# A change to a kernel

A Trainium2 kernel in Tile. Each change is traced through the code before it is run; then its result is given, and at the end why.

## The inputs

The reference program's inputs, by name, type and shape:

~~~text
x: float32 [32, 128, 512]
ctx_2048: float32 [32, 128, 512]
mask_Bx1xSxS2_ff0: float32 [32, 1, 128, 128]
L0_xattn_Wq: float32 [512, 512]
L0_xattn_bq: float32 [512]
L0_xattn_Wk: float32 [512, 128]
L0_xattn_bk: float32 [128]
L0_xattn_Wv: float32 [512, 128]
L0_xattn_bv: float32 [128]
L0_xattn_Wo: float32 [512, 512]
L0_xattn_bo: float32 [512]
L0_xattn_gamma: float32 [512]
L0_xattn_beta: float32 [512]
L1_xattn_ln1_w: float32 [512]
L1_xattn_ln1_b: float32 [512]
L1_xattn_ln2_w: float32 [512]
L1_xattn_ln2_b: float32 [512]
L1_xattn_maa_x: float32 [512]
L1_xattn_maa_w1: float32 [512, 160]
L1_xattn_maa_w2: float32 [5, 32, 512]
L1_xattn_maa_stack: float32 [5, 512]
L1_xattn_time_decay: float32 [512]
L1_xattn_decay_w1: float32 [512, 64]
L1_xattn_decay_w2: float32 [64, 512]
L1_xattn_faaaa: float32 [32, 16]
L1_xattn_Wr: float32 [512, 512]
L1_xattn_Wk: float32 [512, 512]
L1_xattn_Wv: float32 [512, 512]
L1_xattn_Wg: float32 [512, 512]
L1_xattn_Wo: float32 [512, 512]
L1_xattn_gn_w: float32 [512]
L1_xattn_gn_b: float32 [512]
L1_xattn_ffn_maa_k: float32 [512]
L1_xattn_ffn_maa_r: float32 [512]
L1_xattn_ffn_Wk: float32 [512, 512]
L1_xattn_ffn_Wr: float32 [512, 512]
L1_xattn_ffn_Wv: float32 [512, 512]
~~~

## The kernel

This version passes the check below. Parts that the changes do not touch are left out, as marked.

~~~python
from contextlib import ExitStack
from functools import partial
import concourse.bass as bass
import concourse.tile as tile
from concourse import mybir
from concourse._compat import with_exitstack
F32 = mybir.dt.float32
AF = mybir.ActivationFunctionType
ALU = mybir.AluOpType
AX = mybir.AxisListType
P = 128
B = 32
T = 128
E = 512
KC = E // P
G = 2
N = G * T
NG = B // G
S = 16
HC = P // S
DQ = 4
(BQ, LN1W, LN1B, LN2W, LN2B, MAAX, MS0, MS1, MS2, MS3, MS4, TD, U, GNW, GNB, FMK, FMR) = range(17)
NV = 17
@with_exitstack
def xattn_rwkv_kernel(
    ctx: ExitStack,
    tc: tile.TileContext,
    x: bass.AP,
    ctxT: bass.AP,
    prev: bass.AP,
    s0: bass.AP,
    mask: bass.AP,
    Wq: bass.AP,
    Wk: bass.AP,
    Wv: bass.AP,
    Wo0: bass.AP,
    bk: bass.AP,
    bv: bass.AP,
    rows: bass.AP,
    cols: bass.AP,
    maa_w1: bass.AP,
    maa_w2: bass.AP,
    decay_w1: bass.AP,
    decay_w2: bass.AP,
    WrT: bass.AP,
    WkT: bass.AP,
    WvT: bass.AP,
    WgT: bass.AP,
    WoT: bass.AP,
    fWkT: bass.AP,
    fWrT: bass.AP,
    fWvT: bass.AP,
    consts: bass.AP,
    evens: bass.AP,
    out: bass.AP,
):
    nc = tc.nc
    PSUM = bass.MemoryType.PSUM
    cp = ctx.enter_context(tc.tile_pool(name="cp", bufs=1))
    dram = ctx.enter_context(tc.tile_pool(name="dram", bufs=1, space=bass.MemoryType.DRAM))
    ident_t = cp.tile([P, P], F32, name="ident")
    col = cp.tile([P, NV, KC], F32, name="col")
    eps = cp.tile([P, 2], F32, name="eps")
    prevT = cp.tile([P, KC, B, 2], F32, name="prevT")
    nc.sync.dma_start(ident_t, consts[:, 35, :])
# ... lines 66 to 71 stand in the diff
        eng.dma_start(t, w.rearrange("(c p) m -> p c m", p=P))
        return t
    x1d = [dram.tile([T, E], F32, name=f"x1d_{b}") for b in range(B)]
    def layer_norm(pool, src, name, which):
        st = pool.tile([P, nc.vector.BN_STATS_DIM], F32, tag="ln_st", name=f"st_{name}")
        mv = pool.tile([P, nc.vector.BN_AGGR_DIM], F32, tag="ln_mv", name=f"mv_{name}")
        sd = pool.tile([P, 2], F32, tag="ln_sd", name=f"sd_{name}")
        nc.vector.bn_stats(st, src)
        nc.vector.bn_aggr(mv, st)
        nc.scalar.activation(sd[:, 0:1], mv[:, 1:2], AF.Sqrt, bias=eps[:, which : which + 1])
        nc.vector.reciprocal(sd[:, 1:2], sd[:, 0:1])
        z = pool.tile([P, E], F32, tag="z", name=f"z_{name}")
        nc.vector.tensor_scalar(z, src, mv[:, 0:1], sd[:, 1:2], ALU.subtract, ALU.mult)
        return z
    with ExitStack() as sa:
        wa = sa.enter_context(tc.tile_pool(name="wa", bufs=1))
        p1 = sa.enter_context(tc.tile_pool(name="a1", bufs=1))
        p2 = sa.enter_context(tc.tile_pool(name="a2", bufs=2))
        p3 = sa.enter_context(tc.tile_pool(name="a3", bufs=3))
        p4 = sa.enter_context(tc.tile_pool(name="a4", bufs=4))
        ps_sc = sa.enter_context(tc.tile_pool(name="ps_sc", bufs=2, space=PSUM))
        ps_tr = sa.enter_context(tc.tile_pool(name="ps_tr", bufs=2, space=PSUM))
        ps_g = sa.enter_context(tc.tile_pool(name="ps_g", bufs=2, space=PSUM))
        def load_group(gr):
            xs, ms = [], []
            c_sb = p2.tile([P, KC, G, T], F32, tag="ctxT", name=f"ctxT_{gr}")
            for b in range(G):
                x_sb = p4.tile([T, E], F32, tag="x", name=f"x_{gr}_{b}")
                nc.sync.dma_start(x_sb, x[gr * G + b])
                xs.append(x_sb)
                nc.sync.dma_start(
                    c_sb[:, :, b, :], ctxT[gr * G + b].rearrange("(c p) s -> p c s", p=P)
                )
                m_sb = p4.tile([T, T], F32, tag="mask", name=f"mask_{gr}_{b}")
                nc.sync.dma_start(m_sb, mask[gr * G + b])
                ms.append(m_sb)
            return xs, c_sb, ms
        nxt = load_group(0)
        wq = load_w(Wq, E, "wq", wa, nc.scalar)
        wk = load_w(Wk, P, "wk", wa, nc.sync)
        wv = load_w(Wv, P, "wv", wa, nc.sync)
        wo = load_w(Wo0, E, "wo", wa, nc.scalar)
        bk_sb = wa.tile([P, 1], F32, name="bk_sb")
        nc.sync.dma_start(bk_sb, bk)
        ev = wa.tile([P, 2], F32, name="ev")
        nc.sync.dma_start(ev, evens)
        bv_bc = wa.tile([P, P], F32, name="bv_bc")
        nc.sync.dma_start(bv_bc, bv.broadcast_to([P, P]))
        row_bc = wa.tile([P, 3, E], F32, name="row_bc")
        for i in range(3):
            nc.sync.dma_start(row_bc[:, i, :], rows[i : i + 1, :].broadcast_to([P, E]))
        prev_sb = wa.tile([2 * B, E], F32, name="prev_sb")
        nc.sync.dma_start(prev_sb, prev)
        for c in range(KC):
            pt = ps_g.tile([P, E], F32, tag="g", name=f"pprev_{c}")
            nc.tensor.transpose(pt[:, : 2 * B], prev_sb[:, c * P : (c + 1) * P], ident[: 2 * B, : 2 * B])
            nc.vector.tensor_copy(prevT[:, c].rearrange("p b r -> p (b r)"), pt[:, : 2 * B])
        for gr in range(NG):
            xs, c_sb, ms = nxt
            if gr + 1 < NG:
                nxt = load_group(gr + 1)
            xT = p2.tile([P, KC, G, T], F32, tag="xT", name=f"xT_{gr}")
            for b in range(G):
                pt = ps_tr.tile([P, KC, T], F32, tag="tr", name=f"pxT_{gr}_{b}")
                for c in range(KC):
                    nc.tensor.transpose(pt[:, c, :], xs[b][:, c * P : (c + 1) * P], ident)
                nc.scalar.copy(xT[:, :, b, :], pt)
            qT = p2.tile([P, 4, G, T], F32, tag="qT", name=f"qT_{gr}")
            for g in range(4):
                pq = ps_g.tile([P, E], F32, tag="g", name=f"pq_{gr}_{g}")
                for c in range(KC):
                    nc.tensor.matmul(
                        pq[:, :N],
                        wq[:, c, g * P : (g + 1) * P],
                        xT[:, c].rearrange("p b t -> p (b t)"),
                        start=(c == 0),
                        stop=(c == KC - 1),
                    )
                nc.vector.tensor_scalar(
                    qT[:, g].rearrange("p b t -> p (b t)"), pq[:, :N], col[:, BQ, g : g + 1], 0.25, ALU.add, ALU.mult
# ... lines 152 to 154 left out
            for c in range(KC):
                nc.tensor.matmul(
                    pk[:, :N],
# ... lines 158 to 162 left out
            for eo in range(2):
                nc.vector.tensor_scalar(
                    kT[:, :, eo, :],
                    pk[:, :N].rearrange("p (b t) -> p b t", b=G),
                    bk_sb,
                    ev[:, eo : eo + 1],
                    ALU.add,
                    ALU.mult,
                )
            v_sb = p2.tile([T, G, P], F32, tag="v", name=f"v_{gr}")
            for b in range(G):
                pv = ps_g.tile([P, E], F32, tag="g", name=f"pv_{gr}_{b}")
                for c in range(KC):
                    nc.tensor.matmul(
                        pv[:, :P], c_sb[:, c, b, :], wv[:, c, :], start=(c == 0), stop=(c == KC - 1)
                    )
                nc.vector.tensor_add(v_sb[:, b, :], pv[:, :P], bv_bc)
            def weigh(b, o_sb, j, n, pr, rs):
                pT = p2.tile([T, 8, T], F32, tag="pT", name=f"pT_{n}")
                for hh in range(2):
                    pt = ps_tr.tile([P, KC, T], F32, tag="tr", name=f"ppT_{n}_{hh}")
                    for i in range(4):
                        nc.tensor.transpose(pt[:, i, :], pr[:, 4 * hh + i, :], ident)
                    nc.vector.tensor_copy(pT[:, 4 * hh : 4 * hh + 4, :], pt)
                po = ps_g.tile([P, E], F32, tag="g", name=f"po_{n}")
                for h in range(8):
                    kv = 2 * j + h % 2
                    nc.tensor.matmul(
                        po[:, h * S : (h + 1) * S],
                        pT[:, h, :],
                        v_sb[:, b, kv * S : (kv + 1) * S],
                        start=True,
                        stop=True,
                    )
                nc.vector.tensor_tensor(
                    o_sb[:, :, j],
                    po[:, :P].rearrange("p (g e d) -> p g e d", g=4, e=2),
                    rs.rearrange("p (g e) -> p g e", g=4).unsqueeze(3).broadcast_to([T, 4, 2, S]),
                    ALU.mult,
                )
            for b in range(G):
                o_sb = p2.tile([T, 4, 4, 2, S], F32, tag="o", name=f"o_{gr}_{b}")
                units = []
                for j in range(4):
                    n = f"{gr}_{b}_{j}"
                    sc = ps_sc.tile([T, 4, 2, T], F32, tag="sc", name=f"psc_{n}")
                    for g in range(4):
                        nc.tensor.matmul(
                            sc[:, g].rearrange("p e s -> p (e s)"),
                            qT[32 * j : 32 * j + 32, g, b, :],
                            kT[32 * j : 32 * j + 32, b].rearrange("p e s -> p (e s)"),
                            start=True,
                            stop=True,
                        )
                    pr = p3.tile([T, 8, T], F32, tag="pr", name=f"pr_{n}")
                    nc.vector.tensor_tensor(
                        pr,
                        sc.rearrange("p g e s -> p (g e) s"),
                        ms[b].unsqueeze(1).broadcast_to([T, 8, T]),
                        ALU.add,
                    )
                    mx = p3.tile([T, 8], F32, tag="mx", name=f"mx_{n}")
                    nc.vector.tensor_reduce(mx, pr, AX.X, ALU.max)
                    nmx = p3.tile([T, 8], F32, tag="nmx", name=f"nmx_{n}")
                    nc.vector.tensor_scalar_mul(nmx, mx, -1.0)
                    sm = p3.tile([T, 8], F32, tag="sm", name=f"sm_{n}")
                    for h in range(8):
                        nc.scalar.activation(
                            pr[:, h, :], pr[:, h, :], AF.Exp, bias=nmx[:, h : h + 1], accum_out=sm[:, h : h + 1]
                        )
                    rs = p3.tile([T, 8], F32, tag="rs", name=f"rs_{n}")
                    nc.vector.reciprocal(rs, sm)
                    units.append((j, n, pr, rs))
                    if j > 0:
                        weigh(b, o_sb, *units[j - 1])
                weigh(b, o_sb, *units[3])
                n = f"{gr}_{b}"
                oT = p2.tile([P, KC, T], F32, tag="oT", name=f"oT_{n}")
                pt = ps_tr.tile([P, KC, T], F32, tag="tr", name=f"poT_{n}")
                for g in range(4):
                    nc.tensor.transpose(pt[:, g, :], o_sb[:, g].rearrange("p j e d -> p (j e d)"), ident)
                nc.scalar.copy(oT, pt)
                pw = ps_g.tile([P, E], F32, tag="g", name=f"pw_{n}")
                for g in range(4):
                    nc.tensor.matmul(pw, oT[:, g, :], wo[:, g, :], start=(g == 0), stop=(g == 3))
                xb = p2.tile([T, E], F32, tag="xb", name=f"xb_{n}")
                nc.gpsimd.tensor_add(xb, xs[b], row_bc[:, 0, :])
                nc.vector.tensor_add(xb, pw, xb)
                z = layer_norm(p2, xb, f"a_{n}", 0)
                nc.gpsimd.tensor_mul(z, z, row_bc[:, 1, :])
                nc.gpsimd.tensor_add(z, z, row_bc[:, 2, :])
                nc.sync.dma_start(x1d[gr * G + b], z)
            if gr == 0:
# ... lines 256 to 266 stand in the diff
                for d in range(S):
                    nc.scalar.dma_start(
                        wo1[d * HC : (d + 1) * HC], WoT.rearrange("(c h d) m -> d h c m", h=HC, d=S)[d]
                    )
                wv1 = cp.tile([P, KC, E], F32, name="wv1")
                wg1 = cp.tile([P, KC, E], F32, name="wg1")
                for src, dst, n in ((WvT, wv1, "v"), (WgT, wg1, "g")):
                    for half in range(2):
                        tmp = p2.tile([P, 2, E], F32, tag="wtmp", name=f"wtmp_{n}{half}")
                        nc.scalar.dma_start(
                            tmp, src.rearrange("(c p) m -> p c m", p=P)[:, 2 * half : 2 * half + 2, :]
                        )
                        for c in range(2):
                            nc.gpsimd.tensor_copy(
                                dst[:, 2 * half + c].rearrange("p (c d h) -> p c d h", d=S, h=HC),
                                tmp[:, c].rearrange("p (c h d) -> p c d h", h=HC, d=S),
                            )
# ... lines 284 to 289 stand in the diff
                for d in range(S):
                    at = slice(d * HC, (d + 1) * HC)
                    by_d = consts.rearrange("(h d) n m -> d h n m", d=S)[d]
                    nc.scalar.dma_start(take[at], by_d[:, d // 4 * 4 : d // 4 * 4 + 4, :])
                    nc.scalar.dma_start(rows3[at], by_d[:, 32:35, :])
                    nc.scalar.dma_start(
                        gcol[at], cols.rearrange("(h d) v c -> d h v c", d=S)[d][:, GNW : GNB + 1, :]
                    )
                same_t = p1.tile([P, P], F32, name="same")
                nc.scalar.dma_start(same_t, consts[:, 33, :])
                heads8 = same_t.rearrange("p (h d) -> p h d", d=S)[:, :, 0]
                give = cp.tile([P, DQ, DQ, HC], F32, name="give")
                nc.vector.memset(give, 0.0)
                for dd in range(DQ):
                    nc.vector.tensor_copy(give[:, dd, dd, :], heads8)
                share = cp.tile([P, S, HC], F32, name="share")
                nc.vector.tensor_copy(share, heads8.unsqueeze(1).broadcast_to([P, S, HC]))
                centre = cp.tile([P, S, HC], F32, name="centre")
                nc.vector.tensor_copy(centre, rows3[:, 0].rearrange("p (h d) -> p d h", d=S))
                mean = cp.tile([P, 32], F32, name="mean")
                nc.vector.memset(mean, 0.0)
                nc.vector.tensor_copy(mean[:, 0:HC], rows3[:, 2].rearrange("p (h d) -> p h d", d=S)[:, :, 0])
                back_n = p1.tile([P, P], F32, name="back_n")
                nc.vector.memset(back_n, 0.0)
                for c in range(KC):
                    nc.scalar.dma_start(
                        back_n[32 * c : 32 * c + HC], consts.rearrange("(h d) n m -> d h n m", d=S)[0][:, 33, :]
                    )
                back = cp.tile([P, S, HC], F32, name="back")
                nc.vector.tensor_copy(back, back_n.rearrange("p (h d) -> p d h", d=S))
    q1 = ctx.enter_context(tc.tile_pool(name="b1", bufs=1))
# ... lines 321 to 331 stand in the diff
        vx.append(q1.tile([P, KC, G, T + 1], F32, name=f"vx{i}"))
        w4s.append(q1.tile([P, DQ, G, T], F32, name=f"w4{i}"))
# ... lines 334 to 354 stand in the diff
            pt = ps.tile([P, E], F32, tag="g", name=f"pxn{which}_{gr}_{c}")
            for b in range(G):
                nc.tensor.transpose(pt[:, b * T : (b + 1) * T], zs[b][:, c * P : (c + 1) * P], ident)
            nc.scalar.activation(
                xn[:, c, :, 1:],
                pt[:, :N].rearrange("p (b t) -> p b t", b=G),
                AF.Identity,
                bias=col[:, bcol, c : c + 1],
                scale=col[:, wcol, c : c + 1],
            )
        sx = q2.tile([P, KC, G, T], F32, tag="sx", name=f"sx{which}_{gr}")
        nc.vector.tensor_sub(
            sx.rearrange("p c b t -> p (c b) t"),
            xn[:, :, :, 0:T].rearrange("p c b t -> p (c b) t"),
# ... lines 369 to 399 stand in the diff
            for kc in range(KC):
# ... lines 401 to 443 stand in the diff
            for c2 in range(0, KC, 2):
                pps = {}
                for i in ids:
                    pps[i] = ps.tile([P, E], F32, tag="g", name=f"px5_{gr}_{i}_{c2}")
# ... lines 448 to 500 stand in the diff
            ruk = q2.tile([P, G, T], F32, tag="ruk", name=f"ruk_{n}")
            nc.vector.scalar_tensor_tensor(ruk, r, col[:, U, c : c + 1], k[:, :, 1:], ALU.mult, ALU.mult)
# ... lines 503 to 578 stand in the diff
    c = np.zeros((P, 36, P), np.float32)
    for d in range(S):
        c[:, d, :] = head * (at[:, None] == d)
        c[:, 16 + d, :] = head * ((at[None, :] == d) - 1.0 / S)
    c[:, 32, :] = np.eye(P) - head / S
    c[:, 33, :] = head
    c[:, 34, :] = head / S
    c[:, 35, :] = np.eye(P)
    even = (np.arange(P) // S) % 2 == 0
    return c, np.stack([even, ~even], 1).astype(np.float32)
def kernel(**inputs):
    import numpy as np
    import concourse.bacc as bacc
    from concourse.bass_utils import run_bass_kernel_spmd
    i = {k: np.asarray(v) for k, v in inputs.items()}
    ctx_ = i["ctx_2048"]
    a0 = {k[len("L0_xattn_") :]: v for k, v in i.items() if k.startswith("L0_xattn_")}
    a1 = {k[len("L1_xattn_") :]: v for k, v in i.items() if k.startswith("L1_xattn_")}
    def by_g(w):
        return w.reshape(w.shape[:-1] + (8, 4, S)).swapaxes(-3, -2).reshape(w.shape)
    vectors = [by_g(a0["bq"]), a1["ln1_w"], a1["ln1_b"], a1["ln2_w"], a1["ln2_b"], a1["maa_x"]]
    vectors += list(a1["maa_stack"])
    vectors += [a1["time_decay"], a1["faaaa"].reshape(E), a1["gn_w"], a1["gn_b"], a1["ffn_maa_k"], a1["ffn_maa_r"]]
    consts, evens = _constants(np)
    arrays = {
        "x": i["x"],
        "ctxT": ctx_.transpose(0, 2, 1),
        "prev": ctx_[:, 0:2].reshape(2 * B, E),
        "s0": ctx_[:, 2 : 2 + S],
        "mask": i["mask_Bx1xSxS2_ff0"].reshape(B, T, T),
        "Wq": by_g(a0["Wq"]),
        "Wk": a0["Wk"],
        "Wv": a0["Wv"],
        "Wo0": by_g(a0["Wo"].T).T,
        "bk": a0["bk"].reshape(P, 1),
        "bv": a0["bv"].reshape(1, P),
        "rows": np.stack([a0["bo"], a0["gamma"], a0["beta"]]),
        "cols": np.stack(vectors).reshape(NV, KC, P).transpose(2, 0, 1),
        "maa_w1": a1["maa_w1"],
        "maa_w2": a1["maa_w2"].reshape(160, E),
        "decay_w1": a1["decay_w1"],
        "decay_w2": a1["decay_w2"],
        "WrT": a1["Wr"].T,
        "WkT": a1["Wk"].T,
        "WvT": a1["Wv"].T,
        "WgT": a1["Wg"].T,
        "WoT": a1["Wo"].T,
        "fWkT": a1["ffn_Wk"].T,
        "fWrT": a1["ffn_Wr"].T,
        "fWvT": a1["ffn_Wv"].T,
        "consts": consts,
        "evens": evens,
    }
    nc = bacc.Bacc("TRN2", target_bir_lowering=False, num_devices=1)
    sent, args = {}, []
    for name, a in arrays.items():
        a = np.ascontiguousarray(a)
        sent[f"in_{name}_dram"] = a
        args.append(
            nc.dram_tensor(f"in_{name}_dram", a.shape, mybir.dt.from_np(a.dtype), kind="ExternalInput").ap()
        )
    args.append(nc.dram_tensor("out_0_dram", (B, T, E), F32, kind="ExternalOutput").ap())
    with tile.TileContext(nc) as tc:
        xattn_rwkv_kernel(tc, *args)
    r = run_bass_kernel_spmd(nc, [sent], core_ids=[0])
    return r.results[0]["out_0_dram"]
~~~

## The check

Each version is built for the chip and then run in the instruction-level simulator with its race detector on. The run must end, and the outputs must be finite and agree with the reference within bounds. A version can fail by a data race, a semaphore race, a deadlock, NaN or inf, wrong values, a read of memory that it has not written, or a refusal by the build. The simulator fills memory that was never written with NaN and refuses most reads of bytes that still belong to an earlier tile. Tile gives a tile its slot at its first write; tiles of one tag take their slots in the order in which the code first writes them, while other ready work may be reordered; a deadlock over slots is found when the kernel is built.

## Change 1, to the kernel above

~~~diff
--- before.py
+++ after.py
@@ -66,6 +66,8 @@
     nc.sync.dma_start(col, cols)
     nc.vector.memset(eps[:, 0:1], 1e-6)
     nc.vector.memset(eps[:, 1:2], 1e-5)
+    less = cp.tile([P, 1], F32, name="less")
+    nc.gpsimd.memset(less, -0.5)
     ident = ident_t
     def load_w(w, width, name, pool, eng):
         t = pool.tile([P, KC, width], F32, name=name)
@@ -256,11 +258,10 @@
                 w1 = load_w(maa_w1, 160, "w1", cp, nc.scalar)
                 w2 = cp.tile([P, E], F32, name="w2")
                 nc.scalar.dma_start(w2, maa_w2[0:P, :])
-                w2b = cp.tile([32, E], F32, name="w2b")
-                nc.scalar.dma_start(w2b, maa_w2[P:160, :])
                 wd1 = load_w(decay_w1, 64, "wd1", cp, nc.scalar)
-                wd2 = cp.tile([64, E], F32, name="wd2")
-                nc.scalar.dma_start(wd2, decay_w2)
+                wd2 = cp.tile([96, E], F32, name="wd2")
+                nc.scalar.dma_start(wd2[0:64], decay_w2)
+                nc.scalar.dma_start(wd2[64:96], maa_w2[P:160, :])
                 wk1 = load_w(WkT, E, "wk1", cp, nc.scalar)
                 wr1 = load_w(WrT, E, "wr1", cp, nc.scalar)
                 wo1 = cp.tile([P, KC, E], F32, name="wo1")
@@ -284,6 +285,9 @@
                 fk = load_w(fWkT, E, "fk", cp, nc.scalar)
                 fr = load_w(fWrT, E, "fr", cp, nc.scalar)
                 fv = load_w(fWvT, E, "fv", cp, nc.scalar)
+                for w in (wo1, fv):
+                    for c in range(KC):
+                        nc.gpsimd.tensor_scalar_mul(w[:, c], w[:, c], 0.5)
                 take = cp.tile([P, DQ, P], F32, name="take")
                 rows3 = p1.tile([P, 3, P], F32, name="rows3")
                 gcol = cp.tile([P, 2, KC], F32, name="gcol")
@@ -321,11 +325,16 @@
     q2 = ctx.enter_context(tc.tile_pool(name="b2", bufs=2))
     q3 = ctx.enter_context(tc.tile_pool(name="b3", bufs=3))
     q4 = ctx.enter_context(tc.tile_pool(name="b4", bufs=4))
-    ps_vb = ctx.enter_context(tc.tile_pool(name="ps_vb", bufs=2, space=PSUM))
+    q6 = ctx.enter_context(tc.tile_pool(name="b6", bufs=6))
+    ps_vb = ctx.enter_context(tc.tile_pool(name="ps_vb", bufs=3, space=PSUM))
     ps_acc = ctx.enter_context(tc.tile_pool(name="ps_acc", bufs=1, space=PSUM))
-    ps = ctx.enter_context(tc.tile_pool(name="ps", bufs=3, space=PSUM))
+    ps = ctx.enter_context(tc.tile_pool(name="ps", bufs=4, space=PSUM))
     def mat(t):
         return t.rearrange("p d h -> p (d h)")
+    def flat(t):
+        return t.rearrange("p b t -> p (b t)")
+    def whole(t):
+        return t.rearrange("p c b t -> p (c b t)")
     kx, vx, w4s = [], [], []
     for i in range(2):
         kx.append(q1.tile([P, KC, G, T + 1], F32, name=f"kx{i}"))
@@ -334,21 +343,35 @@
         nc.gpsimd.memset(kx[i], 0.0)
         nc.gpsimd.memset(vx[i], 0.0)
         nc.gpsimd.memset(w4s[i], 0.0)
+    class Group:
+        pass
     def load1(gr):
-        x1 = []
+        g = Group()
+        g.gr = gr
+        g.x1 = []
         for b in range(G):
-            t = q4.tile([T, E], F32, tag="x1", name=f"x1_{gr}_{b}")
+            t = q6.tile([T, E], F32, tag="x1", name=f"x1_{gr}_{b}")
             nc.sync.dma_start(t, x1d[gr * G + b])
-            x1.append(t)
-        st = q2.tile([P, G, KC, S], F32, tag="s0", name=f"s0_{gr}")
+            g.x1.append(t)
+        g.st = q3.tile([P, G, KC, S], F32, tag="s0", name=f"s0_{gr}")
         for b in range(G):
             nc.sync.dma_start(
-                st[:, b],
+                g.st[:, b],
                 s0[gr * G + b].rearrange("r e -> (r e)").rearrange("(c p d) -> p c d", c=KC, d=S),
             )
-        return x1, st
-    def shifted(x1, gr, which, wcol, bcol, row):
-        zs = [layer_norm(q2, x1[b], f"{which}_{gr}_{b}", 1) for b in range(G)]
+        return g
+    def norm(src, name):
+        st = q2.tile([P, nc.vector.BN_STATS_DIM], F32, tag="ln_st", name=f"st_{name}")
+        mv = q2.tile([P, nc.vector.BN_AGGR_DIM], F32, tag="ln_mv", name=f"mv_{name}")
+        sd = q2.tile([P, 2], F32, tag="ln_sd", name=f"sd_{name}")
+        nc.vector.bn_stats(st, src)
+        nc.vector.bn_aggr(mv, st)
+        nc.vector.tensor_scalar_add(sd[:, 0:1], mv[:, 1:2], 1e-5)
+        nc.gpsimd.tensor_tensor(sd[:, 1:2], sd[:, 0:1], less[:, 0:1], ALU.pow)
+        z = q4.tile([P, E], F32, tag="z", name=f"z_{name}")
+        nc.vector.tensor_scalar(z, src, mv[:, 0:1], sd[:, 1:2], ALU.subtract, ALU.mult)
+        return z
+    def shift(zs, gr, which, wcol, bcol, row):
         xn = q2.tile([P, KC, G, T + 1], F32, tag="xn", name=f"xn{which}_{gr}")
         nc.scalar.copy(xn[:, :, :, 0], prevT[:, :, gr * G : (gr + 1) * G, row])
         for c in range(KC):
@@ -369,31 +392,20 @@
             xn[:, :, :, 1 : T + 1].rearrange("p c b t -> p (c b) t"),
         )
         return xn, sx
-    def mixed(xn, sx, vec, name):
-        t = q3.tile([P, KC, G, T], F32, tag="x5", name=name)
+    def mixed(xn, sx, vec, pool, tag, name):
+        t = pool.tile([P, KC, G, T], F32, tag=tag, name=name)
         for c in range(KC):
             nc.vector.scalar_tensor_tensor(
                 t[:, c], sx[:, c], col[:, vec, c : c + 1], xn[:, c, :, 1:], ALU.mult, ALU.add
             )
         return t
-    def project(w, src, m0, m, name):
+    def project(w, src, m0, m, name, to=0):
         pp = ps.tile([P, E], F32, tag="g", name=name)
         for c in range(KC):
             nc.tensor.matmul(
-                pp[:m, :N],
-                w[:, c, m0 : m0 + m],
-                src[:, c].rearrange("p b t -> p (b t)"),
-                start=(c == 0),
-                stop=(c == KC - 1),
+                pp[to : to + m, :N], w[:, c, m0 : m0 + m], flat(src[:, c]), start=(c == 0), stop=(c == KC - 1)
             )
-        return pp[:m, :N]
-    def by_token(src, b, w, name):
-        pp = ps.tile([P, E], F32, tag="g", name=name)
-        for c in range(KC):
-            nc.tensor.matmul(pp, src[:, c, b, :], w[:, c, :], start=(c == 0), stop=(c == KC - 1))
-        return pp
-    def flat(t):
-        return t.rearrange("p b t -> p (b t)")
+        return pp[to : to + m, :N]
     def project2(w, src, c, name):
         pp = ps.tile([P, E], F32, tag="g", name=name)
         for i in range(2):
@@ -401,43 +413,29 @@
                 nc.tensor.matmul(
                     pp[:, i * N : (i + 1) * N],
                     w[:, kc, (c + i) * P : (c + i + 1) * P],
-                    src[:, kc].rearrange("p b t -> p (b t)"),
+                    flat(src[:, kc]),
                     start=(kc == 0),
                     stop=(kc == KC - 1),
                 )
         return pp
-    def ds_of(q):
-        return [(2 * (q % 2) + j, 2 * (q // 2) + i) for j in range(2) for i in range(2)]
-    def read_out(q, a, acc):
-        for k in (0, 2, 1, 3):
-            j, dd = ds_of(q)[k]
-            nc.tensor.matmul(
-                acc[32 * j : 32 * j + 32, :N],
-                give[:, dd].rearrange("p e h -> p (e h)"),
-                flat(a[:, k]),
-                start=(dd == 0),
-                stop=(dd == DQ - 1),
-            )
-    def put_out(n, c, acc, own, att, sq):
-        raw = q2.tile([P, G, T], F32, tag="raw", name=f"raw_{n}")
-        nc.vector.tensor_add(flat(raw), acc[:, :N], flat(own))
-        pc = ps.tile([P, E], F32, tag="g", name=f"pc_{n}")
-        nc.tensor.matmul(pc[:, :N], mat(centre), flat(raw), start=True, stop=True)
-        nc.scalar.activation(flat(att[:, c]), pc[:, :N], AF.Copy, scale=gcol[:, 0, c : c + 1])
-        nc.scalar.activation(flat(sq[:, c]), pc[:, :N], AF.Square)
-    late = []
-    nxt = load1(0)
-    for gr in range(NG):
-        x1, st = nxt
-        if gr + 1 < NG:
-            nxt = load1(gr + 1)
-        xn, sx = shifted(x1, gr, "t", LN1W, LN1B, 1)
-        xx = mixed(xn, sx, MAAX, f"xx_{gr}")
-        h0 = q2.tile([P, N], F32, tag="h0", name=f"h0_{gr}")
-        nc.scalar.activation(h0, project(w1, xx, 0, P, f"ph0_{gr}"), AF.Tanh)
-        h1 = q2.tile([32, N], F32, tag="h1", name=f"h1_{gr}")
-        nc.scalar.activation(h1, project(w1, xx, P, 32, f"ph1_{gr}"), AF.Tanh)
-        def x5s(ids):
+    def by_token(src, b, w, name):
+        pp = ps.tile([P, E], F32, tag="g", name=name)
+        for c in range(KC):
+            nc.tensor.matmul(pp, src[:, c, b, :], w[:, c, :], start=(c == 0), stop=(c == KC - 1))
+        return pp
+    def front(g):
+        gr = g.gr
+        def norms():
+            g.zs = [norm(g.x1[b], f"t_{gr}_{b}") for b in range(G)]
+        def turn():
+            g.xn, g.sx = shift(g.zs, gr, "t", LN1W, LN1B, 1)
+            g.xx = mixed(g.xn, g.sx, MAAX, q3, "x5", f"xx_{gr}")
+        def hidden():
+            g.h0 = q1.tile([P, N], F32, tag="h0", name=f"h0_{gr}")
+            nc.scalar.activation(g.h0, project(w1, g.xx, 0, P, f"ph0_{gr}"), AF.Tanh)
+            g.hd = q1.tile([96, N], F32, tag="hd", name=f"hd_{gr}")
+            nc.scalar.activation(g.hd[64:96], project(w1, g.xx, P, 32, f"ph1_{gr}", 64), AF.Tanh)
+        def x5s(*ids):
             ts = {}
             for i in ids:
                 ts[i] = q3.tile([P, KC, G, T], F32, tag="x5", name=f"x5_{gr}_{i}")
@@ -448,53 +446,154 @@
                 for c in (c2, c2 + 1):
                     at = slice((c - c2) * N, (c - c2 + 1) * N)
                     for i in ids:
-                        lo = 32 * (i % 4)
-                        hi, wi = (h0, w2) if i < 4 else (h1, w2b)
+                        lo, hi, wi = (32 * i, g.h0, w2) if i < 4 else (64, g.hd, wd2)
                         nc.tensor.matmul(
-                            pps[i][:, at], wi[lo : lo + 32, c * P : (c + 1) * P], hi[lo : lo + 32, :], start=True, stop=True
+                            pps[i][:, at],
+                            wi[lo : lo + 32, c * P : (c + 1) * P],
+                            hi[lo : lo + 32, :],
+                            start=True,
+                            stop=True,
                         )
                 for i in ids:
                     for c in (c2, c2 + 1):
                         at = slice((c - c2) * N, (c - c2 + 1) * N)
                         nc.vector.scalar_tensor_tensor(
-                            flat(ts[i][:, c]), pps[i][:, at], col[:, MS0 + i, c : c + 1], flat(sx[:, c]), ALU.add, ALU.mult
+                            flat(ts[i][:, c]),
+                            pps[i][:, at],
+                            col[:, MS0 + i, c : c + 1],
+                            flat(g.sx[:, c]),
+                            ALU.add,
+                            ALU.mult,
                         )
             for i in ids:
                 tf = ts[i].rearrange("p c b t -> p (c b) t")
-                nc.gpsimd.tensor_add(tf, tf, xn[:, :, :, 1:].rearrange("p c b t -> p (c b) t"))
+                nc.gpsimd.tensor_add(tf, tf, g.xn[:, :, :, 1:].rearrange("p c b t -> p (c b) t"))
             return [ts[i] for i in ids]
-        xw, xk5 = x5s((1, 0))
-        dd1 = q2.tile([64, N], F32, tag="dd", name=f"dd_{gr}")
-        nc.scalar.activation(dd1, project(wd1, xw, 0, 64, f"pdd_{gr}"), AF.Tanh)
-        ew = q2.tile([P, KC, G, T], F32, tag="ew", name=f"ew_{gr}")
-        for c in range(KC):
-            pp = ps.tile([P, E], F32, tag="g", name=f"pew_{gr}_{c}")
-            nc.tensor.matmul(pp[:, :N], wd2[:, c * P : (c + 1) * P], dd1, start=True, stop=True)
-            nc.scalar.activation(flat(ew[:, c]), pp[:, :N], AF.Exp, bias=col[:, TD, c : c + 1])
-        k5, v5 = kx[gr % 2], vx[gr % 2]
-        r5 = q2.tile([P, KC, G, T], F32, tag="r", name=f"r_{gr}")
+        def mix10():
+            g.xw, g.xk = x5s(1, 0)
+        def decay1():
+            nc.scalar.activation(g.hd[0:64], project(wd1, g.xw, 0, 64, f"pdd_{gr}"), AF.Tanh)
+        def decay2():
+            g.ew = q1.tile([P, KC, G, T], F32, tag="ew", name=f"ew_{gr}")
+            for c in range(KC):
+                pp = ps.tile([P, E], F32, tag="g", name=f"pew_{gr}_{c}")
+                nc.tensor.matmul(pp[:, :N], wd2[0:64, c * P : (c + 1) * P], g.hd[0:64], start=True, stop=True)
+                nc.scalar.activation(flat(g.ew[:, c]), pp[:, :N], AF.Exp, bias=col[:, TD, c : c + 1])
         def heads(src, w, dst, tag):
             for c in range(0, KC, 2):
                 pp = project2(w, src, c, f"p{tag}_{gr}_{c}")
                 nc.scalar.copy(dst[:, c : c + 2], pp.rearrange("p (c b t) -> p c b t", c=2, b=G))
-        heads(xk5, wk1, k5[:, :, :, 1:], "k")
-        xv5, xr5 = x5s((2, 3))
-        heads(xv5, wv1, v5[:, :, :, 1:], "v")
-        heads(xr5, wr1, r5, "r")
-        gt = q2.tile([P, KC, G, T], F32, tag="gt", name=f"gt_{gr}")
-        (xg5,) = x5s((4,))
-        for c in range(0, KC, 2):
-            pp = project2(wg1, xg5, c, f"pg_{gr}_{c}")
-            nc.scalar.activation(gt[:, c : c + 2].rearrange("p c b t -> p (c b t)"), pp, AF.Silu)
-        att = q1.tile([P, KC, G, T], F32, tag="att", name=f"att_{gr}")
-        sq = q1.tile([P, KC, G, T], F32, tag="sq", name=f"sq_{gr}")
+        def keys():
+            g.k = kx[gr % 2]
+            heads(g.xk, wk1, g.k[:, :, :, 1:], "k")
+        def mix23():
+            g.xv, g.xr = x5s(2, 3)
+        def values():
+            g.v = vx[gr % 2]
+            heads(g.xv, wv1, g.v[:, :, :, 1:], "v")
+        def receptances():
+            g.r = q2.tile([P, KC, G, T], F32, tag="r", name=f"r_{gr}")
+            heads(g.xr, wr1, g.r, "r")
+        def mix4():
+            (g.xg,) = x5s(4)
+        def gates():
+            g.gt = q2.tile([P, KC, G, T], F32, tag="gt", name=f"gt_{gr}")
+            for c in range(0, KC, 2):
+                pp = project2(wg1, g.xg, c, f"pg_{gr}_{c}")
+                gc = whole(g.gt[:, c : c + 2])
+                nc.scalar.activation(gc, pp, AF.Tanh, scale=0.5)
+                nc.vector.scalar_tensor_tensor(gc, gc, 1.0, pp, ALU.add, ALU.mult)
+        return [norms, turn, hidden, mix10, decay1, keys, mix23, values, receptances, mix4, gates, decay2]
+    def tail(g):
+        gr = g.gr
+        def spreads():
+            nc.gpsimd.tensor_tensor(g.rstd, g.rstd, less.broadcast_to([P, N]), ALU.pow)
+        def gate():
+            for c2 in range(0, KC, 2):
+                pbs = [ps.tile([P, E], F32, tag="g", name=f"pb_{gr}_{c2 + i}") for i in range(2)]
+                for i in range(2):
+                    at = slice(32 * (c2 + i), 32 * (c2 + i) + 32)
+                    nc.tensor.matmul(pbs[i][:, :N], mat(back)[at], g.rstd[at], start=True, stop=True)
+                for i in range(2):
+                    c = c2 + i
+                    nc.vector.tensor_mul(flat(g.att[:, c]), pbs[i][:, :N], flat(g.att[:, c]))
+                    nc.vector.scalar_tensor_tensor(
+                        flat(g.gt[:, c]), flat(g.att[:, c]), gcol[:, 1, c : c + 1], flat(g.gt[:, c]), ALU.add, ALU.mult
+                    )
+        def wo(b):
+            nc.vector.tensor_add(g.x1[b], by_token(g.gt, b, wo1, f"pwo_{gr}_{b}"), g.x1[b])
+        def norms():
+            g.z2 = [norm(g.x1[b], f"c_{gr}_{b}") for b in range(G)]
+        def turn():
+            xn2, sx2 = shift(g.z2, gr, "c", LN2W, LN2B, 0)
+            g.yk = mixed(xn2, sx2, FMK, q2, "x6", f"xk_{gr}")
+            g.yr = mixed(xn2, sx2, FMR, q2, "x6", f"xr_{gr}")
+        def kk():
+            g.kk = q3.tile([P, KC, G, T], F32, tag="x5", name=f"kk_{gr}")
+            for c in range(0, KC, 2):
+                pp = project2(fk, g.yk, c, f"pkk_{gr}_{c}")
+                kc = whole(g.kk[:, c : c + 2])
+                nc.scalar.activation(kc, pp, AF.Relu)
+                nc.scalar.activation(kc, kc, AF.Square)
+        g.rr = [None] * G
+        def rr(b):
+            g.rr[b] = q4.tile([T, E], F32, tag="z", name=f"rr_{gr}_{b}")
+            nc.scalar.activation(g.rr[b], by_token(g.yr, b, fr, f"prr_{gr}_{b}"), AF.Tanh, scale=0.5)
+        def kv(b):
+            t = g.rr[b]
+            nc.vector.scalar_tensor_tensor(t, t, 1.0, by_token(g.kk, b, fv, f"pkv_{gr}_{b}"), ALU.add, ALU.mult)
+            nc.gpsimd.tensor_add(t, t, g.x1[b])
+            nc.sync.dma_start(out[gr * G + b], t)
+        return [
+            spreads,
+            gate,
+            partial(wo, 0),
+            partial(wo, 1),
+            norms,
+            turn,
+            kk,
+            partial(rr, 0),
+            partial(rr, 1),
+            partial(kv, 0),
+            partial(kv, 1),
+        ]
+    def ds_of(q):
+        return [(2 * (q % 2) + j, 2 * (q // 2) + i) for j in range(2) for i in range(2)]
+    late = []
+    def read_out(q, a, acc):
+        for i in (0, 2, 1, 3):
+            j, dd = ds_of(q)[i]
+            nc.tensor.matmul(
+                acc[32 * j : 32 * j + 32, :N],
+                give[:, dd].rearrange("p e h -> p (e h)"),
+                flat(a[:, i]),
+                start=(dd == 0),
+                stop=(dd == DQ - 1),
+            )
+    def put_out(g, c, acc, own):
+        n = f"{g.gr}_{c}"
+        raw = q1.tile([P, G, T], F32, tag="raw", name=f"raw_{n}")
+        nc.vector.tensor_add(flat(raw), acc[:, :N], flat(own))
+        pc = ps.tile([P, E], F32, tag="g", name=f"pc_{n}")
+        nc.tensor.matmul(pc[:, :N], mat(centre), flat(raw), start=True, stop=True)
+        nc.scalar.activation(flat(g.att[:, c]), pc[:, :N], AF.Copy, scale=gcol[:, 0, c : c + 1])
+        sq = q2.tile([P, N], F32, tag="sq", name=f"sq_{n}")
+        nc.scalar.activation(sq, pc[:, :N], AF.Square)
+        at = slice(32 * c, 32 * c + 32)
+        pvar = ps.tile([P, E], F32, tag="g", name=f"pvar_{n}")
+        nc.tensor.matmul(pvar[at, :N], mean, sq, start=True, stop=True)
+        nc.scalar.activation(g.rstd[at], pvar[at, :N], AF.Identity, bias=eps[at, 1:2])
+    def recurrence(g, between):
+        gr = g.gr
+        g.att = q1.tile([P, KC, G, T], F32, tag="att", name=f"att_{gr}")
+        g.rstd = q2.tile([P, N], F32, tag="rstd", name=f"rstd_{gr}")
         for c in range(KC):
             n = f"{gr}_{c}"
-            k, v, r = k5[:, c], v5[:, c], r5[:, c]
+            k, v, r = g.k[:, c], g.v[:, c], g.r[:, c]
             w4 = w4s[c % 2]
             nc.scalar.activation(
                 w4[:, :, :, 1:T],
-                ew[:, c, :, 0 : T - 1].unsqueeze(1).broadcast_to([P, DQ, G, T - 1]),
+                g.ew[:, c, :, 0 : T - 1].unsqueeze(1).broadcast_to([P, DQ, G, T - 1]),
                 AF.Exp,
                 scale=-1.0,
             )
@@ -503,76 +602,64 @@
             pd = ps.tile([P, E], F32, tag="g", name=f"pd_{n}")
             nc.tensor.matmul(pd[:, :N], mat(share), flat(ruk), start=True, stop=True)
             own = q2.tile([P, G, T], F32, tag="own", name=f"own_{n}")
-            nc.vector.tensor_tensor(
-                own, pd[:, :N].rearrange("p (b t) -> p b t", b=G), v[:, :, 1:], ALU.mult
-            )
-            acc = ps_acc.tile([P, E], F32, tag="acc", name=f"acc_{n}")
+            nc.vector.tensor_tensor(own, pd[:, :N].rearrange("p (b t) -> p b t", b=G), v[:, :, 1:], ALU.mult)
+            acc = None
             for q in range(4):
-                vb = ps_vb.tile([P, DQ, G, T], F32, tag="vb", name=f"vb_{n}_{q}")
-                for i in (0, 2, 1, 3):
-                    j, dd = ds_of(q)[i]
-                    at = slice(32 * j, 32 * j + 32)
-                    nc.tensor.matmul(vb[:, i], take[at, dd, :], v[at, :, 0:T], start=True, stop=True)
-                while late:
-                    late.pop(0)()
-                j0, d0 = ds_of(q)[0]
+                ds = ds_of(q)
+                vbs = [ps_vb.tile([P, 2, G, T], F32, tag="vb", name=f"vb_{n}_{q}_{j}") for j in range(2)]
+                for i in range(2):
+                    for j in range(2):
+                        row, dd = ds[2 * j + i]
+                        at = slice(32 * row, 32 * row + 32)
+                        nc.tensor.matmul(vbs[j][:, i], take[at, dd, :], v[at, :, 0:T], start=True, stop=True)
+                a = q3.tile([P, DQ, G, T], F32, tag="a", name=f"a_{n}_{q}")
+                j0, d0 = ds[0]
                 nc.scalar.copy(
-                    vb[:, :, :, 0].rearrange("p (j i) b -> p j i b", j=2),
-                    st[:, :, c].rearrange("p b (j i) -> p j i b", j=4)[:, j0 : j0 + 2, d0 : d0 + 2],
+                    a[:, :, :, 0].rearrange("p (j i) b -> p j i b", j=2),
+                    g.st[:, :, c].rearrange("p b (j i) -> p j i b", j=4)[:, j0 : j0 + 2, d0 : d0 + 2],
                 )
-                nc.vector.tensor_tensor(
-                    vb[:, :, :, 1:T],
-                    vb[:, :, :, 1:T],
-                    k[:, :, 1:T].unsqueeze(1).broadcast_to([P, DQ, G, T - 1]),
-                    ALU.mult,
-                )
-                a = q3.tile([P, DQ, G, T], F32, tag="a", name=f"a_{n}_{q}")
+                for j in range(2):
+                    nc.vector.tensor_tensor(
+                        a[:, 2 * j : 2 * j + 2, :, 1:T],
+                        vbs[j][:, :, :, 1:T],
+                        k[:, :, 1:T].unsqueeze(1).broadcast_to([P, 2, G, T - 1]),
+                        ALU.mult,
+                    )
+                af = a.rearrange("p d b t -> p (d b t)")
                 nc.vector.tensor_tensor_scan(
-                    a.rearrange("p d b t -> p (d b t)"),
-                    w4.rearrange("p d b t -> p (d b t)"),
-                    vb.rearrange("p d b t -> p (d b t)"),
-                    0.0,
-                    ALU.mult,
-                    ALU.add,
+                    af, w4.rearrange("p d b t -> p (d b t)"), af, 0.0, ALU.mult, ALU.add
                 )
                 ad = a.rearrange("p d b t -> p d (b t)")
                 nc.gpsimd.tensor_mul(ad, ad, flat(r).unsqueeze(1).broadcast_to([P, DQ, N]))
-                late.append(partial(read_out, q, a, acc))
-            late.append(partial(put_out, n, c, acc, own, att, sq))
-        while late:
-            late.pop(0)()
-        pvar = ps.tile([P, E], F32, tag="g", name=f"pvar_{gr}")
-        for c in range(KC):
-            nc.tensor.matmul(pvar[32 * c : 32 * c + 32, :N], mean, flat(sq[:, c]), start=True, stop=True)
-        rstd = q2.tile([P, N], F32, tag="rstd", name=f"rstd_{gr}")
-        nc.scalar.activation(rstd, pvar[:, :N], AF.Sqrt, bias=eps[:, 1:2])
-        nc.vector.reciprocal(rstd, rstd)
-        for c2 in range(0, KC, 2):
-            pbs = [ps.tile([P, E], F32, tag="g", name=f"pb_{gr}_{c2 + i}") for i in range(2)]
-            for i in range(2):
-                at = slice(32 * (c2 + i), 32 * (c2 + i) + 32)
-                nc.tensor.matmul(pbs[i][:, :N], mat(back)[at], rstd[at], start=True, stop=True)
-            for i in range(2):
-                c = c2 + i
-                nc.vector.tensor_mul(flat(att[:, c]), pbs[i][:, :N], flat(att[:, c]))
-                nc.vector.scalar_tensor_tensor(
-                    flat(gt[:, c]), flat(att[:, c]), gcol[:, 1, c : c + 1], flat(gt[:, c]), ALU.add, ALU.mult
-                )
-        for b in range(G):
-            nc.vector.tensor_add(x1[b], by_token(gt, b, wo1, f"pwo_{gr}_{b}"), x1[b])
-        xn2, sx2 = shifted(x1, gr, "c", LN2W, LN2B, 0)
-        xk = mixed(xn2, sx2, FMK, f"xk_{gr}")
-        xr = mixed(xn2, sx2, FMR, f"xr_{gr}")
-        kk = q3.tile([P, KC, G, T], F32, tag="x5", name=f"kk_{gr}")
-        for c in range(KC):
-            nc.scalar.activation(flat(kk[:, c]), project(fk, xk, c * P, P, f"pkk_{gr}_{c}"), AF.Relu)
-            nc.scalar.activation(flat(kk[:, c]), flat(kk[:, c]), AF.Square)
-        for b in range(G):
-            rr = q2.tile([T, E], F32, tag="rr", name=f"rr_{gr}_{b}")
-            nc.scalar.activation(rr, by_token(xr, b, fr, f"prr_{gr}_{b}"), AF.Sigmoid)
-            nc.vector.tensor_mul(rr, by_token(kk, b, fv, f"pkv_{gr}_{b}"), rr)
-            nc.gpsimd.tensor_add(rr, rr, x1[b])
-            nc.sync.dma_start(out[gr * G + b], rr)
+                between(4 * c + q)
+                if len(late) > 1:
+                    late.pop(0)()
+                if acc is None:
+                    acc = ps_acc.tile([P, E], F32, tag="acc", name=f"acc_{n}")
+                def out_of(q=q, a=a, acc=acc, c=c, own=own):
+                    read_out(q, a, acc)
+                    if q == 3:
+                        put_out(g, c, acc, own)
+                late.append(out_of)
+    groups = {0: load1(0), 1: load1(1)}
+    for f in front(groups[0]):
+        f()
+    for gr in range(NG):
+        before = tail(groups.pop(gr - 1)) if gr else []
+        behind = front(groups[gr + 1]) if gr + 1 < NG else []
+        def between(i):
+            for fs, lo in ((before, 2), (behind, 0)):
+                n, at = len(fs), max(i - lo, 0)
+                if i >= lo:
+                    for f in fs[at * n // (16 - lo) : (at + 1) * n // (16 - lo)]:
+                        f()
+        recurrence(groups[gr], between)
+        if gr + 2 < NG:
+            groups[gr + 2] = load1(gr + 2)
+    while late:
+        late.pop(0)()
+    for f in tail(groups[NG - 1]):
+        f()
 def _constants(np):
     head = np.kron(np.eye(P // S), np.ones((S, S)))
     at = np.arange(P) % S
~~~

### Trace

1. Hunks in order.
- Setup: `less` [P,1] = -0.5 in `cp`.
- Weights: `w2b` goes, and `wd2` grows to 96 rows, with `maa_w2[P:160]` in rows 64..95.
- `wo1` and `fv` are scaled by 0.5 on GpSimd.
- Pools: `q6` added, `ps_vb` 3 bufs, `ps` 4; helpers `flat` and `whole`.
- `load1`: a `Group`, `x1` in q6, `s0` in q3. `norm`: pow replaces Sqrt and reciprocal, `z` in q4.
- `mixed` takes a pool and tag; `project` takes an output row `to`.
- The main loop becomes `front`, `tail`, `recurrence`, with `between` interleaving them. The scan input moves from PSUM to `a`. `read_out` lags through `late`.

2. PSUM. `vb` [P,2,G,T] is 2·2·128·4 = 2048 B, one bank. The banks are 3 + 1 + 4 = 8, exactly full. `ps_sc`, `ps_tr` and `ps_g` belong to `sa`, which closes earlier.

3. SBUF in the second phase, padded to 32 B. `cp`: eight weights 65536; ident 512, col 288, eps 32, prevT 1024, less 32, w1 2560, w2 2048, wd1 1024, wd2 2048, take 2048, gcol 32, give/share/centre/back 2048, mean 128. That makes 79360.
q1: kx 8256, vx 8256, w4 8192, h0 1024, hd 1024, ew 4096, raw 1024, att 4096 = 35968.
q2: xn 8256, sx 8192, ruk 2048, own 2048, r 8192, gt 8192, x6 8192, sq 2048, rstd 2048, ln 192 = 49408.
q3: s0 1536, x5 12288, a 12288 = 26112. q4: 8192. q6: 12288.
The total is 211328 against about 208 KiB, the size the Trainium skill's SBUF page gives after the descriptor scratch. It fits with about 1,500 B left, provided the left-out lines add no tile. In the first phase `cp` shrinks by about 2 KiB.

4. Row tiles and banks. In the recurrence, `row, dd = ds[2 * j + i]`. For q=0, ds = (0,0),(0,1),(1,0),(1,1), so `vbs[0]` gets row tile 0 only and `vbs[1]` row tile 1 only. For q=3 they are rows 2 and 3. The Trainium skill's PSUM page warns of different row tiles writing one bank × quadrant; each bank here has one row tile. In `x5s` each id has its own `pps[i]`, and id 4 uses rows 64..95 of both `wd2` and `g.hd`. Those rows are written by the new DMA and by `hidden`, whose `project(..., 64)` writes PSUM rows 64..95, so the partitions match.

5. When do the pieces run? `front` has n=12, lo=0: norms i1, turn i2, hidden i3, mix10 i5, decay1 i6, keys i7, mix23 i9, values i10, receptances i11, mix4 i13, gates i14, decay2 i15. `tail` has n=11, lo=2 (14 places): spreads i3, gate i4, wo0 i5, wo1 i7, norms i8, turn i9, kk i10, rr0 i12, rr1 i13, kv0 i14, kv1 i15. At i15 both slices end at n, so nothing is dropped.

6. `late`. Unit 0 leaves [0], unit 1 [0,1], unit 2 writes a2 and pops 0, and unit 3 writes a3 in a0's slot after the read of a0 was issued. Three `a` slots suffice. At unit 4, `acc_1` is only named. Unit 5 pops unit 3, whose `put_out` reads acc_0. Unit 6 pops unit 4, the first write of acc_1. One `acc` slot therefore creates no cycle.

7. Does `spreads` run before the last quarter of `g.rstd` exists? At a group's end `late` holds units 14 and 15. The next group's unit 0 pops 14, and unit 1 pops 15 with `put_out` c=3. `spreads` comes at i3, after it. All 128 rows have been written: M=32 at each `at`, where the zero columns of `mean` give 1e-5, finite under the power -0.5.

8. `att` has one buffer. The new group's first write is in `put_out` c=0 at unit 5, after `between(5)`. The old group's last read is `gate` at i4. The margin is one unit, and it holds. `rstd` has two slots, and its first write in unit 5 does not meet the old one.

9. Tag `x5`, 3 slots: xx i2 (read i3); xw, xk i5 (read i6, i7); xv, xr i9. kk at i10 is written before `values`, and takes the third slot because xk was released at i7. xg at i13 follows the release of xv at i10. The next xx follows xr, and the next xk follows kk, whose last read is i15. No tile waits on a later instruction.

10. Other tags. `gt`: gr-1 is last read at i7, and gr+1 is first written at i14, so 2 suffice. `ew`: last read at unit 12, rewritten at i15. `hd`: last read in decay2 at i15, rewritten at i3. `h0`: reads end at i9, next write i3. `xn`/`sx`: the front tile lives i2..i13 and the tail one only i9. `z`: two at i1, two at i8, rr at i12 and i13, in 4 slots. `x6`: reads end at i13. `x1`: groups gr, gr+1, gr+2 fill 6, since `load1(gr + 2)` follows kv1. `own`: written at units 0, 4, 8 and read at 5, 9, so 2 suffice. `kx`/`vx`: front(gr+1) writes the other parity, and `tail` does not read them.

11. Closures. `out_of` fixes q, a, acc, c and own by default arguments, and `g` is the parameter of its own `recurrence` call. `groups.pop(gr - 1)` leaves NG-1 for the final `tail`, after the flush of `late`.

12. Scan. `a[:, :, :, 0]` is copied from the state and 1:T comes from vbs·k, so all of `a` is written. Column 0 of w4 is zero by its memset, so each row restarts from the state. The output overwrites its own second input at the same address; each element is consumed before its result exists. Both SBUF inputs start at partition 0, so the mixed-quadrant hang does not apply. `nc.gpsimd.tensor_mul` touches SBUF only.

13. Numbers. silu(x) = 0.5·x·(1+tanh(x/2)): `gates` gives twice that, and halved `wo1` restores it through the linear gate. Sigmoid likewise with `fv`. Each is scaled once, under `gr == 0`, after its DMA, and neither has another reader. The group-norm power -0.5 acts on variance + 1e-5, the same quantity as before. `norm` adds 1e-5, matching the old `which` = 1.

14. Is `nc.gpsimd.tensor_tensor(..., ALU.pow)` legal? The operands are SBUF fp32 of equal shape, with `less` broadcast. The Trainium skill does not say which ALU operations GpSimd takes. No printed line refutes it, yet this remains open. In `gates` and `kv` the Vector operation has one PSUM input, which is allowed.

15. Weighing: no slot cycle, unwritten read or bank clash follows from the printed lines. The tightest places are the about 1,500 B of space and the single `att` buffer, whose order is closed by `gate` at i4 before `put_out` at unit 5. The riskiest new access is the GpSimd power on `g.rstd`, whose data is closed by the pop at unit 1 before `spreads` at i3. The forecast is a pass, with a build refusal over the power or the space as the remaining risk.

Verdict before the run: it passes the check (chance of passing: 80 in 100).

### Result

The version passed the check. It also gave the right result on a Trainium2 chip.

## Why change 1 passed

A near version read memory that it had not written, or went out of bounds:

~~~text
RuntimeError: Attempt to read data for sbuf tensor rstd_0_8349 (id: 1216) accessed memory that's potentially conflicting with
  - pT_15_1_2_7997 (line 183, id: 1174)
~~~

From that version to this one:

~~~diff
--- before.py
+++ after.py
@@ -642,8 +642,4 @@
                         put_out(g, c, acc, own)
                 late.append(out_of)
-    def merged(xs, ys):
-        both = [((i + 0.5) / len(xs), 0, f) for i, f in enumerate(xs)]
-        both += [((i + 0.5) / len(ys), 1, f) for i, f in enumerate(ys)]
-        return [f for _, _, f in sorted(both, key=lambda e: e[:2])]
     groups = {0: load1(0), 1: load1(1)}
     for f in front(groups[0]):
@@ -652,8 +648,10 @@
         before = tail(groups.pop(gr - 1)) if gr else []
         behind = front(groups[gr + 1]) if gr + 1 < NG else []
-        pieces = merged(before, behind)
         def between(i):
-            for f in pieces[i * len(pieces) // 16 : (i + 1) * len(pieces) // 16]:
-                f()
+            for fs, lo in ((before, 2), (behind, 0)):
+                n, at = len(fs), max(i - lo, 0)
+                if i >= lo:
+                    for f in fs[at * n // (16 - lo) : (at + 1) * n // (16 - lo)]:
+                        f()
         recurrence(groups[gr], between)
         if gr + 2 < NG:
~~~

`g.rstd` is filled a quarter at a time by `put_out`, and `spreads` reads all 128 rows. At a group's end `late` holds units 14 and 15. The next group pops unit 14 at unit 0 and unit 15, which writes rows 96..127, at unit 1, but only after `between(1)`. The line `for fs, lo in ((before, 2), (behind, 0)):` starts the tail at i=2, and the slice arithmetic puts `spreads` at i=3, two calls after that pop.

The near version merged 11 tail pieces and 12 front pieces. The keys put front `norms` (0.5/12) first and `spreads` (0.5/11) second. `pieces[1 * 23 // 16 : 2 * 23 // 16]` is piece 1, so `spreads` ran in `between(1)`, before the pop. The last quarter of `rstd_0` had no write yet, and its bytes still belonged to `pT_15_1_2`, a tile of the closed first phase. The message names that pair; that rows 96..127 are the ones is derived from the code. The deciding rule, no read before the tile's own write in program order, comes from the check and the message. Tile orders traced accesses and cannot wait for a write traced later. The near version on a chip: not run.

The trace in hindsight. The forecast was right. Step 7 decided it: the pop at unit 1 issues the last `put_out` before `spreads` at i3, which is exactly the point where the near version failed. Recounted: the schedule of 12 and 11 pieces, the 8 PSUM banks, the 211328 B with about 1,500 B left, and the slot turns of `x5`, `a`, `acc` and `att` all agree with the code. The space sum in step 3 rested on the left-out lines adding no tile, and step 14 left the GpSimd `ALU.pow` open. The pass in the build and on the chip settles both: the kernel fits, and the power is accepted and gives right values.

To carry over. When a consumer is moved into an interleaved schedule while its producer sits in a deferred list, count the call index of the consumer against the pop that issues the last producer, including which comes first within one iteration.
